# A change to a kernel

A Trainium2 kernel in raw Bass. Each change is traced through the code before it is run; then its result is given, and at the end why.

## The inputs

From the reference program:

~~~python
kernel_name = 'mk_gnn_preln_d4_gnn_r32_7f8534'
~~~

The reference program's inputs, by name, type and shape:

~~~text
x: float32 [3125, 256]
src: int32 [50000]
dst: int32 [50000]
edge_weight: float32 [50000]
L0_gnn_eps: float32 [1]
L0_gnn_W1: float32 [256, 256]
L0_gnn_b1: float32 [256]
L0_gnn_g1: float32 [256]
L0_gnn_be1: float32 [256]
L0_gnn_W2: float32 [256, 256]
L0_gnn_b2: float32 [256]
L0_gnn_g2: float32 [256]
L0_gnn_be2: float32 [256]
L1_gnn_W1: float32 [256, 256]
L1_gnn_b1: float32 [256]
L1_gnn_W2: float32 [512, 256]
L1_gnn_b2: float32 [256]
L1_gnn_Wl: float32 [512, 256]
L1_gnn_bl: float32 [256]
L1_gnn_root_idx: int32 [128]
L2_gnn_W: float32 [256, 256]
L2_gnn_b: float32 [256]
L3_gnn_W1: float32 [256, 1024]
L3_gnn_att_src1: float32 [4, 256]
L3_gnn_att_dst1: float32 [4, 256]
L3_gnn_b1: float32 [1024]
L3_gnn_gn_w: float32 [1024]
L3_gnn_gn_b: float32 [1024]
L3_gnn_gn_ms: float32 [1024]
L3_gnn_W2: float32 [1024, 256]
L3_gnn_att_src2: float32 [1, 256]
L3_gnn_att_dst2: float32 [1, 256]
L3_gnn_b2: float32 [256]
~~~

## The kernel

This version passes the check below. Parts that the changes do not touch are left out, as marked.

~~~python
from contextlib import ExitStack
import concourse.bass as bass
from concourse import mybir
ALU = mybir.AluOpType
ACT = mybir.ActivationFunctionType
F32 = mybir.dt.float32
BF16 = mybir.dt.bfloat16
I32 = mybir.dt.int32
U32 = mybir.dt.uint32
U16 = mybir.dt.uint16
AX_X = mybir.AxisListType.X
N = 3125
Q = 125
NB = N // Q
D = 256
KT = D // 128
E = 50000
EC = E // Q
HEADS = 4
WIDE = HEADS * D
CT = WIDE // 128
ROWS = NB * 128
SC = 8
NSC = EC // SC
EA = 4
ECC = EC // EA
ZQ = 4
ZR = 25
KB = SC // 4
TRASH = ROWS * N
HALF = [(0, 13), (13, 12)]
COLS = [nj * Q for j0, nj in HALF]
CHUNKS = [[(0, 4 * Q), (4 * Q, 4 * Q), (8 * Q, 4 * Q), (12 * Q, Q)], [(0, 4 * Q), (4 * Q, 4 * Q), (8 * Q, 4 * Q)]]
MGROUPS = [[(0, 4), (4, 4), (8, 4), (12, 1)], [(0, 4), (4, 4), (8, 4)]]
PAIRS_OF = [[(b, min(2, nj - b)) for b in range(0, nj, 2)] for j0, nj in HALF]
SIZES = [4, 4, 4, 4, 4, 2, 2, 1]
PG = [(sum(SIZES[:g]), SIZES[g]) for g in range(len(SIZES))]
PARTS = 5
PB = NB // PARTS
PW = PB * Q
LCHUNKS = [(0, 3 * Q), (3 * Q, 2 * Q)]
PUNITS = [(g, part) for g in range(len(SIZES)) for part in range(PARTS)]
LAYERS = 6
TS = 3
CS = 3
STEPS = 2 * HEADS
LCR = 6
HCR = 6
TR = 4
YR = 6
LATER = 2
LN_EPS = 1e-5
BN_EPS = 1e-5
ROUND = 12582912.0
CREDIT = 2
class Chain:
    def __init__(self, eng, sem):
        self.eng, self.sem, self.n, self.iv, self.per = eng, sem, 0, None, 0
    def value(self):
        return self.n if self.iv is None else self.iv * self.per + self.n
    def mark(self, ins):
        self.n += 1
        ins.then_inc(self.sem, 1)
    def join(self, but=0):
        self.eng.wait_ge(self.sem, self.value() - but)
    def __call__(self, ins):
        self.mark(ins)
        self.join()
    def loop(self, trips, per):
        with self.eng.Fori(0, trips) as iv:
            n0 = self.n
            self.iv, self.per = iv, per
            yield iv
            assert self.n - n0 == per, (self.n - n0, per)
        self.iv = None
        self.n = n0 + per * trips
def gnn_stack(nc, x, src, dst, edge_weight, eps0, W01, b01, g01, be01, W02, b02, g02, be02,
              W11, b11, W12, b12, Wl1, bl1, root_idx, W2, b2, W31, as31, ad31, b31, gnw, gnb, gnms,
              W32, as32, ad32, b32, out):
    with ExitStack() as ctx:
        sems = {}
        def S(name):
            if name not in sems:
                sems[name] = ctx.enter_context(nc.semaphore(name))
            return sems[name]
        def sb(name, shape, dt=F32):
            return ctx.enter_context(nc.sbuf_tensor(name, shape, dt))
        pairs = nc.dram_tensor("pairs", (TRASH + SC * 128, 2), F32, kind="Internal").ap()
        wt_d = nc.dram_tensor("wt_d", (NB, 128, N), F32, kind="Internal").ap()
        ct_d = nc.dram_tensor("ct_d", (NB, 128, N), U16, kind="Internal").ap()
        uv_d = [nc.dram_tensor(f"uv{s}_d", (HEADS + 1, 2, COLS[s]), F32, kind="Internal").ap() for s in range(2)]
        wide_d = nc.dram_tensor("wide_d", (128, CT, N), F32, kind="Internal").ap()
        x_d = nc.dram_tensor("x_d", (Q, NB * D), F32, kind="Internal").ap()
        pair_rows = pairs[0:TRASH, :].rearrange("(i p c) t -> i p c t", p=128, c=N)
        X = sb("X", [128, NB, D])
        H = sb("H", [128, NB, D])
        B = sb("B", [128, NB * D])
        Fb = sb("Fb", [128, KT * N])
        R = sb("R", [128, 4 * N])
        PT = sb("PT", [128, 4 * 4 * Q])
        Bn = B[:, :].rearrange("p (j f) -> p j f", f=D)
        F = Fb[:, :].rearrange("p (k n) -> p k n", k=KT)
        G = R[:, 0:2 * N].rearrange("p (k n) -> p k n", k=KT)
        Xf, Hf = [t[:, :, :].rearrange("p j f -> p (j f)") for t in (X, H)]
        LW = COLS[0]
        HW = LW // 2 + 1
        PR = [R[:, s * 8 * PW:(s + 1) * 8 * PW].rearrange("p (m n t) -> p m n t", m=4, t=2) for s in range(2)]
        WSTF = [R[:, 16 * PW:20 * PW], B[:, 2816:2816 + 4 * PW]]
        CSTF = [PT[:, 0:2 * PW], B[:, 0:2 * PW]]
        WST = [t.rearrange("p (b c) -> p b c", b=PB) for t in WSTF]
        CST = [t.bitcast(U16).rearrange("p (b c) -> p b c", b=PB) for t in CSTF]
        aggL = R[:, 0:2 * LW].rearrange("p (k c) -> p k c", k=KT)
        C16 = [R[:, 2 * LW + s * HW:2 * LW + (s + 1) * HW].bitcast(U16) for s in range(CS)]
        TL = [R[:, 2 * N + s * LW:2 * N + (s + 1) * LW] for s in range(TS)]
# ... lines 115 to 118 left out
        LC = [R[:, TR * LW + s * HW:TR * LW + (s + 1) * HW].bitcast(U16) for s in range(LCR)]
        TT = [R[:, s * LW:(s + 1) * LW] for s in range(TR)]
        UV = [[t[:, 0:2 * LW], t[:, 2 * LW:2 * N]] for t in (Hf, B)]
        LCH = [B[:, s * HW:(s + 1) * HW].bitcast(U16) for s in range(HCR)]
# ... lines 123 to 131 left out
        NYC = len(CHUNKS[0]) + len(CHUNKS[1])
# ... lines 133 to 135 left out
        den_of = [denB if k % 2 else (PT[:, 0:LW] if k % 4 else Xf[:, 2 * LW:3 * LW]) for k in range(STEPS)]\
# ... lines 137 to 143 left out
        ident = sb("ident", [128, 128])
        ones = sb("ones", [128, 128])
# ... lines 146 to 167 left out
        dcol = sb("dcol", [128, HALF[0][1]])
# ... lines 169 to 175 left out
        CW = EA * Q
# ... lines 177 to 203 left out
        W = SC * Q
        TRI = R[0:Q, M0:M0 + CW]
        TW = [R[0:Q, M0 + CW + i * (W // 2):M0 + CW + (i + 1) * (W // 2)].bitcast(BF16) for i in range(SC)]
# ... lines 207 to 209 left out
        ps = ctx.enter_context(nc.psum_tensor("ps", [128, 8, 512], F32))
        block = ctx.enter_context(nc.Block())
        NCH = [(n0, min(4 * Q, N - n0)) for n0 in range(0, N, 4 * Q)]
        JP = [(j, min(2, NB - j)) for j in range(0, NB, 2)]
        CB = [(j, min(4, NB - j)) for j in range(0, NB, 4)]
        QG = [(k, j, nj) for j, nj in CB for k in range(KT)]
        WSLOT = [(c % 2) * 4096 if c < len(NCH) - 1 else 8192 for c in range(len(NCH))]
        WSEM = [f"wide_in{c % 2}" if c < len(NCH) - 1 else "wide_in_last" for c in range(len(NCH))]
        NL0, NTR = 4 * len(PUNITS), PB * len(PUNITS)
        def items(k):
            layer, h = divmod(k, 2)
            if layer:
                return [("out", b0, nb) for b0, nb in PAIRS_OF[h]]
            nc_ = len(CHUNKS[h])
            seq = []
            for c in range(nc_ + 1):
                if c < nc_:
                    seq += [("mid", c, co) for co in range(KT)]
                if c:
                    seq += [("bn", b0, nb) for b0, nb in PAIRS_OF[h] if 4 * (c - 1) <= b0 < 4 * c]
            return seq
        AUX = [("w2T", None)] + [("root1", None), ("rootr1", None)]
        PLAN = [[[] for j in range(NB)] for k in range(LAYERS + 1)]
        PLAN[0][NB - 1] = [1]
        PLAN[1][0] = [2]
        for k in range(LAYERS):
            at = 1 if k + 1 < 4 else 2
            for it in items(k):
                AUX.append((it, k))
                PLAN[k + 1][min(at, NB - 1)].append(len(AUX) - 1)
                at += 1
            if k == 1:
                AUX.append(("rootr2", None))
                PLAN[2][at].append(len(AUX) - 1)
        NAUX = len(AUX)
        MID = {}
# ... lines 246 to 248 left out
        FIRST = [min(i for i, (it, kk) in enumerate(AUX) if kk == k) for k in range(LAYERS)]
        LAST = [max(i for i, (it, kk) in enumerate(AUX) if kk == k) for k in range(LAYERS)]
        EVA = [sum(4 if i % 2 == 0 else 3 for i in range(k)) for k in range(LAYERS + 1)]
        EVD = [3 * k for k in range(LAYERS + 1)]
# ... lines 253 to 259 left out
        def bank_of(f, c):
            return (f * 3 + c, 0) if c < 3 else (6, f * Q)
        def ev_acts(k):
            return 4 if k % 2 == 0 else 3
        def results(k):
            half = k % 2
            if k >= STEPS:
                return 1 + len(PAIRS_OF[half])
            return 1 + 3 * len(CHUNKS[half]) + (len(MGROUPS[half]) + 1 if k < STEPS - 2 else 0)
        PRE = [len(MGROUPS[0]) + 1, len(MGROUPS[1]) + 1]
        aux0 = [sum(PRE) + sum(results(i) for i in range(k)) for k in range(STEPS)]
        pre2 = aux0[-1] + results(STEPS - 1)
        aux0 += [pre2 + sum(PRE), pre2 + sum(PRE) + results(STEPS)]
        YN = STEPS // 2 * KT * NYC
        def yn(k, c, co):
            return (k // 2) * KT * NYC + (k % 2) * KT * len(CHUNKS[0]) + c * KT + co
        EVS = [7, 6]
        ev0 = [sum(EVS[i % 2] for i in range(k)) for k in range(STEPS + 3)]
        LNP = [(0, 0, NB), (1, 0, NB)] + [(l,) + HALF[h] for l in (2, 3) for h in range(2)]
        LNAT = 9
        def lnpart(l, half):
            return l if l < 2 else 2 * l - 2 + half
        NCHH = [(HALF[h][0] * Q + o, w) for h in range(2) for o, w in CHUNKS[h]]
        colb = sb("colb", [128, 2 * KT])
        @block.sync
        def _(sp):
            sp.dma_start(dst_i, dst.rearrange("(c k) -> c k", k=CW)).then_inc(S("dst_in"), 16)
            sp.dma_start(src_i, src.rearrange("(c k) -> c k", k=CW)).then_inc(S("src_in"), 16)
            sp.dma_start(wgt_c, edge_weight.rearrange("(c k) -> c k", k=CW)).then_inc(S("wgt_in"), 16)
            sp.dma_start(X[0:Q, :, :], x.rearrange("(j p) f -> p j f", p=Q)).then_inc(S("x_in"), 16)
            sp.wait_ge(S("zero_made"), 1)
            flat = pairs[0:TRASH, :].rearrange("(i p r c) t -> i p r (c t)", p=128, r=ZR, c=N // ZR)
# ... lines 292 to 294 left out
            for i in range(NB + ZQ):
                if i >= ZQ:
                    sp.wait_ge(S(f"zeroed{i % ZQ}"), 16 * (i // ZQ))
                    sp.sem_inc(S("zero_ok"), 1)
                if i < NB:
                    sp.dma_start(flat[i], zero).then_inc(S(f"zeroed{i % ZQ}"), 16)
# ... lines 301 to 319 left out
            def pair_load(i):
                g, part = PUNITS[i]
                j0, nb = PG[g]
                if part == 0:
                    windows = sp.value_load(rneed[0:1, g:g + 1], min_val=1, max_val=NSC)
                    sp.wait_ge(S("rounds_done"), windows)
                    sp.sem_inc(S("pairs_begun"), 1)
                if i >= 2:
                    sp.wait_ge(S("l0_pe"), 4 * (i - 1))
# ... lines 329 to 351 left out
            for q in range(4 * NB, 6 * NB):
                k, j = divmod(q, NB)
                c0, w = HALF[k % 2][0] * Q, COLS[k % 2]
                n = q - 4 * NB
                if n >= CS:
                    sp.wait_ge(S("cast"), n - CS + 1)
                sp.dma_start(C16[n % CS][:, 0:w], ct_d[j, :, c0:c0 + w]).then_inc(S(f"c16_in{n % CS}"), 16)
            def lc_load(r, j, half):
                sp.dma_start(LC[r % LCR][:, 0:COLS[half]], ct_d[j, :, HALF[half][0] * Q:HALF[half][0] * Q + COLS[half]])\
                    .then_inc(S(f"lc_in{r % LCR}"), 16)
            def uv_rows(n, row, half, set_):
                nj = HALF[half][1]
                sp.wait_ge(S("uvr_made"), n + 1)
                sp.dma_start(uv_d[half][row].rearrange("t (j q) -> (t j) q", q=Q), uvr[0:2 * nj, :])\
                    .then_inc(S("uv_out"), 16)
                sp.wait_ge(S("uv_out"), 16 * (n + 1))
                sp.dma_start(UV[set_][half], uv_d[half][row].rearrange("t c -> (t c)").partition_broadcast(128))\
                    .then_inc(S(f"uv_in{half}"), 16)
            def y_store(k, c, co):
                n = yn(k, c, co)
                o, w = CHUNKS[k % 2][c]
                o += HALF[k % 2][0] * Q
                sp.wait_ge(S("y_made"), n + 1)
                sp.dma_start(wide_d[:, (k // 2) * KT + co, o:o + w], yT[:, n % YR, 0:w]).then_inc(S(f"y_out{n % YR}"), 16)
            def result_out(p, i):
                y0 = 1 + len(CHUNKS[p % 2])
                if y0 <= i < y0 + 2 * len(CHUNKS[p % 2]):
                    y_store(p, (i - y0) // KT, (i - y0) % KT)
                if i == results(p) - 1 and p < STEPS - 2:
                    uv_rows(p + 2, p // 2 + 1, p % 2, 0)
            sp.wait_ge(S("l12_pe"), 6 * NB)
# ... lines 383 to 391 left out
            for q in range(STEPS * NB):
                k, j = divmod(q, NB)
                if q < LCR:
                    sp.wait_ge(S("l3_max"), 2 * NB - LCR + q + 1)
# ... lines 396 to 400 left out
                if q == LCR - 1:
                    uv_rows(1, 0, 1, 0)
                if j >= LCR and k >= 1:
                    result_out(k - 1, j - LCR - 2 - LATER)
                if j == NB - 1 and k >= 1:
                    for m in range(1, LCR + 1):
                        result_out(k - 1, NB - 1 + m - LCR - 2 - LATER)
            for i in range(results(STEPS - 1)):
                result_out(STEPS - 1, i)
            for s in range(YR):
                sp.wait_ge(S(f"y_out{s}"), 16 * len(range(s, YN, YR)))
            for c in [0, 1, len(NCH) - 1] + list(range(2, len(NCH) - 1)):
                n0, nn = NCH[c]
                if c == 0:
                    sp.wait_ge(S("l3_pe"), STEPS * NB)
                    sp.wait_ge(S("l3_den"), STEPS * NB)
                    sp.wait_ge(S("l3_t"), STEPS * NB)
                if 2 <= c < len(NCH) - 1:
                    sp.wait_ge(S("ring_pe"), base["z3"] + 4 * (c - 1))
                slot = R[:, WSLOT[c]:WSLOT[c] + CT * nn].rearrange("p (t n) -> p t n", t=CT)
                sp.dma_start(slot, wide_d[:, :, n0:n0 + nn]).then_inc(S(WSEM[c]), 16)
            sp.dma_start(Xf[0:Q, :], x_d[:, :]).then_inc(S("x_back"), 16)
            sp.wait_ge(S("hmax"), 2 * NB)
            sp.wait_ge(S("ring_pe"), base["z3"] + NB)
            for r in range(LCR):
                lc_load(NB * (STEPS + 2) + r, r, 0)
            uv_rows(STEPS, HEADS, 0, 1)
            uv_rows(STEPS + 1, HEADS, 1, 1)
            for q in range(STEPS * NB + LCR, (STEPS + 2) * NB):
                k, j = divmod(q, NB)
                sp.wait_ge(S("l3_t"), q - LCR + 1)
                lc_load(2 * NB + q, j, k % 2)
# ... lines 433 to 438 left out
        def _(pool):
            g = nc.gpsimd
            link = Chain(pool, S("pool_chain"))
            link(g.memset(ident[:, :], 0.0))
            g.affine_select(out=ident[:, :], in_=ident[:, :], compare_op=ALU.not_equal, fill=1.0, base=0,
                            pattern=[[-1, 128]], channel_multiplier=1).then_inc(S("ident_made"), 1)
            link(g.memset(TRI, 1.0))
# ... lines 446 to 448 left out
            g.iota(node[:, :], pattern=[[Q, NB]], base=0, channel_multiplier=1,
                   allow_small_or_imprecise_dtypes=True).then_inc(S("pool_consts"), 1)
            g.iota(tnum[0:1, :], pattern=[[1, NSC]], base=1, channel_multiplier=0,
                   allow_small_or_imprecise_dtypes=True).then_inc(S("pool_consts"), 1)
            g.iota(iota, pattern=[[1, 4 * Q]], base=0, channel_multiplier=0,
                   allow_small_or_imprecise_dtypes=True).then_inc(S("pool_consts"), 1)
            pool.wait_ge(S("zero_tail"), 16)
            pool.wait_ge(S("need_made"), 1)
            for t in range(NSC):
                pool.wait_ge(S("merged"), t + 1)
                if t < NSC // 3:
                    blocks = pool.value_load(bneed[0:1, t:t + 1], min_val=1, max_val=NB)
                    pool.wait_ge(S("zero_ok"), blocks)
                    pool.sem_inc(S("rounds_begun"), 1)
                elif t == NSC // 3:
                    pool.wait_ge(S("zero_ok"), NB)
                if t:
                    pool.wait_ge(S(f"scattered{(t - 1) % 2}"), 16 * SC * ((t + 1) // 2))
                    pool.sem_inc(S("rounds_done"), 1)
                for i in range(SC):
                    c = t * SC + i
                    pool.indirect_dma_start(pairs, bass.IndirectOffsetOnAxis(ap=key_u[:, c:c + 1], axis=0),
                                            val[:, c, :], None, compute_op=ALU.add).then_inc(S(f"scattered{t % 2}"), 16)
            pool.wait_ge(S(f"scattered{(NSC - 1) % 2}"), 16 * SC * (NSC // 2))
            pool.sem_inc(S("rounds_done"), 1)
            def hc_load(r):
                half = r % 2
                pool.dma_start(LCH[r % HCR][:, 0:COLS[half]],
                             ct_d[r // 2, :, HALF[half][0] * Q:HALF[half][0] * Q + COLS[half]])\
                    .then_inc(S(f"hc_in{r % HCR}"), 16)
            pool.wait_ge(S("l3_pe"), STEPS * NB)
# ... lines 480 to 484 left out
        def _(pe):
            mm = nc.tensor.matmul
            def ring_wait(name, n):
                if n >= 4 or (n == 0 and base[name]):
                    pe.wait_ge(S("ring_ev"), base[name] + max(n - 3, 0))
            def features_group(n, node_major, k, j, nj):
                for m in range(nj):
                    last = tr(ps[:, n % 4, m * Q:(m + 1) * Q], node_major[0:Q, j + m, k * 128:(k + 1) * 128],
                              ident[0:Q, 0:Q])
                last.then_inc(S("ring_pe"), 1)
            def feature_product(name, w, inp, ready=None):
                n = 0
                for m, (n0, nn) in enumerate(NCH):
                    if ready:
                        pe.wait_ge(S(ready), KT * (m + 1))
                    for c in range(KT):
                        ring_wait(name, n)
                        for k in range(KT):
                            last = mm(ps[:, n % 4, 0:nn], w[:, k, c * 128:(c + 1) * 128], inp[:, k, n0:n0 + nn],
                                      start=k == 0, stop=k == KT - 1)
                        last.then_inc(S("ring_pe"), 1)
                        n += 1
            def to_nodes(name, feat, ready):
                for n, (j, nj) in enumerate(JP):
                    pe.wait_ge(S(ready), KT * ((j + nj - 1) // 4 + 1))
                    ring_wait(name, n)
                    for m in range(nj):
                        for k in range(KT):
                            last = tr(ps[0:Q, n % 4, m * D + k * 128:m * D + (k + 1) * 128],
                                      feat[:, k, (j + m) * Q:(j + m + 1) * Q], ident[:, :])
                    last.then_inc(S("ring_pe"), 1)
# ... lines 516 to 518 left out
            tr(ps[0:1, 7, 0:ECC], bmax[0:ECC, 0:1], ident[0:ECC, 0:ECC])
            tr(ps[0:1, 7, ECC:2 * ECC], bmin[0:ECC, 0:1], ident[0:ECC, 0:ECC]).then_inc(S("needT"), 1)
            pe.wait_ge(S("key_made"), 1)
            pe.wait_ge(S("wgt_in"), 16)
# ... lines 523 to 529 left out
            def key_rows(t):
                if t >= 2:
                    pe.wait_ge(S("same_made"), SC * (t - 1))
                for c in range(SC):
                    k = key[:, t * SC + c:t * SC + c + 1]
                    last = tr(ps[0:Q, (t % 2) * 2 + c // 4, c % 4 * Q:(c % 4 + 1) * Q], k.to_broadcast([Q, Q]),
                              ident[0:Q, 0:Q])
                last.then_inc(S("rows_made"), 1)
            def sums(t):
                if t >= 2:
                    pe.wait_ge(S("merged"), t - 1)
                for c0 in range(SC):
                    pe.wait_ge(S("same_made"), SC * t + c0 + 1)
                    for c in range(c0, SC):
                        last = mm(ps[0:Q, 4 + t % 2, c * 4:(c + 1) * 4], TW[c0][:, c * Q:(c + 1) * Q],
                                  vals[:, t * SC + c0, :], start=c0 == 0 and c == 0, stop=c0 == c, skip_group_check=True)
                    last.then_inc(S("same_used"), 1)
# ... lines 547 to 690 left out
            def score_columns(j0, nj):
                for j in range(j0, j0 + nj):
                    for k in range(KT):
                        last = mm(ps[0:Q, 6, j * 2 * HEADS:(j + 1) * 2 * HEADS], F[:, k, j * Q:(j + 1) * Q],
                                  va[:, k, :], start=k == 0, stop=k == KT - 1)
                return last
            pe.wait_ge(S("aux_dve"), NAUX)
            pe.wait_ge(S("vsq_made"), 1)
            for k in range(KT):
                last = mm(ps[:, 7, 0:HEADS], ones[:, :], vsq[:, k, :], start=k == 0, stop=k == KT - 1)
            for k in range(CT):
                last = mm(ps[:, 7, HEADS:HEADS + 1], ones[:, :], vsb[:, k:k + 1], start=k == 0, stop=k == CT - 1,
                          skip_group_check=True)
            last.then_inc(S("norms_pe"), 1)
            for n, (k, j, nj) in enumerate(QG):
# ... lines 706 to 708 left out
                features_group(n, Bn, k, j, nj)
                if k == KT - 1 and n >= 2 * KT:
                    pe.wait_ge(S("ring_ev"), base["h5"] + n + 1 - 2 * KT)
                    score_columns(*CB[n // KT - 2])
# ... lines 713 to 716 left out
            pe.wait_ge(S("kb_made"), 1)
            def aux_bank(a, two, first):
                n = a - 1 if two and not first else a
                if n > 0:
                    pe.wait_ge(S("aux_free"), n)
                return 6 + a % 2 if two else 7
            def max_columns(half, g, bank):
                b0, nb = MGROUPS[half][g]
                for b in range(nb):
                    last = tr(ps[0:Q, bank, b * Q:(b + 1) * Q],
                                               macc[half][0:Q, (b0 + b) * Q:(b0 + b + 1) * Q], ident[0:Q, 0:Q])
                last.then_inc(S("aux_full"), 1)
            def uv_columns(n, half, bank):
                nj = HALF[half][1]
                pe.wait_ge(S("uv_made"), n + 1)
                tr(ps[0:2 * nj, bank, 0:Q], uvc[0:Q, 0:2 * nj], ident[0:Q, 0:Q])\
                    .then_inc(S("aux_full"), 1)
            def prelude(a0, sem, n0):
                a = a0
                for half in range(2):
                    for g in range(len(MGROUPS[half])):
                        bank = aux_bank(a, True, a == a0)
                        if g == 0:
                            pe.wait_ge(S(sem), NB * (half + 1) if sem == "l3_max" else 2 * NB)
                        max_columns(half, g, bank)
                        a += 1
                    uv_columns(n0 + half, half, aux_bank(a, True, False))
                    a += 1
            def den_columns(p, bank):
                j0, nj = HALF[p % 2]
                pe.wait_ge(S("l3_den"), NB * (p + 1))
                for b in range(nj):
                    last = mm(ps[0:Q, bank, b:b + 1], den_of[p][0:Q, b * Q:(b + 1) * Q], ones[0:Q, 0:1],
                              start=True, stop=True, skip_group_check=True)
                last.then_inc(S("aux_full"), 1)
            def den_row(p, c, bank):
                o, w = CHUNKS[p % 2][c]
                if c == 0:
                    pe.wait_ge(S("den_inverted"), p + 1)
                for b in range(o // Q, (o + w) // Q):
                    last = tr(ps[:, bank, b * Q - o:(b + 1) * Q - o], dcol[0:Q, b:b + 1].to_broadcast([Q, 128]),
                              ident[0:Q, 0:Q])
                last.then_inc(S("aux_full"), 1)
            def project(p, c, co, bank):
                o, w = CHUNKS[p % 2][c]
                if c == 0 and co == 0:
                    pe.wait_ge(S("agg_ev"), ev0[p + 1])
                m = (p // 2) * D + co * 128
                for f in range(KT):
                    last = mm(ps[:, bank, 0:w], w31[:, f, m:m + 128], aggT[0][:, f, o:o + w], start=f == 0, stop=f == KT - 1)
                last.then_inc(S("aux_full"), 1)
            def result(p, i, two=False):
                if not 0 <= i < results(p):
                    return
                y0 = 1 + len(CHUNKS[p % 2])
                m0 = y0 + 2 * len(CHUNKS[p % 2])
# ... lines 773 to 779 left out
                elif i < results(p) - 1:
                    if i == m0:
                        pe.wait_ge(S("l3_max"), 2 * NB + NB * (p + 1))
                    max_columns(p % 2, i - m0, bank)
                else:
                    uv_columns(p + 2, p % 2, bank)
            def unit(q, rows):
                k, j = divmod(q, NB)
                half = k % 2
                pe.wait_ge(S("l3_t"), q + 1)
                for f in range(KT):
                    for c, (o, w) in enumerate(CHUNKS[half]):
                        bank, at = bank_of(f, c)
                        if j == 0 and k not in (0, STEPS) and bank < 6:
                            pe.wait_ge(S("agg_ev"), ev0[k - 1] + bank + 1)
                        if j == 0 and bank == 6 and f == 0:
                            pe.wait_ge(S("aux_free"), sum(PRE) if k == 0 else aux0[k - 1] if k < STEPS else aux0[k])
                        last = mm(ps[:, bank, at:at + w], rows[0:Q, j, f * 128:(f + 1) * 128], TT[q % TR][0:Q, o:o + w],
                                  start=j == 0 and at == 0, stop=j == NB - 1, skip_group_check=c == 3)
                last.then_inc(S("l3_pe"), 1)
            prelude(0, "l3_max", 0)
            for q in range(STEPS * NB):
                unit(q, Bn)
                if q >= NB:
                    result(q // NB - 1, q % NB - 2)
            for i in range(results(STEPS - 1)):
                result(STEPS - 1, i, True)
            pe.wait_ge(S("agg_ev"), ev0[STEPS])
            pe.wait_ge(S("aux_free"), pre2)
            pe.wait_ge(S("v2_made"), 1)
            n = 0
            for c, (n0, nn) in enumerate(NCH):
                pe.wait_ge(S("wide_norm"), CT * (c + 1))
                slot = R[:, WSLOT[c]:WSLOT[c] + CT * nn].rearrange("p (t n) -> p t n", t=CT)
                for b in range(nn // Q):
                    ring_wait("z3", n)
                    for t in range(CT):
                        last = mm(ps[0:Q, n % 4, 0:D + 2], slot[:, t, b * Q:(b + 1) * Q], w32[:, t, :],
                                  start=t == 0, stop=t == CT - 1)
                    last.then_inc(S("ring_pe"), 1)
                    n += 1
            pe.wait_ge(S("ring_ev"), base["z3"] + NB)
            def out_pair(p, n, bank):
                b0, nb = PAIRS_OF[p % 2][n]
                if n == 0:
                    pe.wait_ge(S("agg_ev"), ev0[p + 1])
                for m in range(nb):
                    for f in range(KT):
                        last = tr(ps[0:Q, bank, m * D + f * 128:m * D + (f + 1) * 128],
                                                   aggT[1][:, f, (b0 + m) * Q:(b0 + m + 1) * Q], ident[:, :])
                last.then_inc(S("aux_full"), 1)
            def out_result(p, i, two=False):
                if not 0 <= i < results(p):
                    return
                bank = aux_bank(aux0[p] + i, two, i == 0)
                if i == 0:
                    den_columns(p, bank)
                else:
                    out_pair(p, i - 1, bank)
# ... lines 839 to 843 left out
            for i in range(results(STEPS + 1)):
                out_result(STEPS + 1, i, True)
        @block.scalar
        def _(act):
            a = nc.scalar.activation
            act.wait_ge(S("edgeT"), 1)
            a(wgt.rearrange("p (c i) -> p i c", i=EA), ps[0:Q, 5, 0:EC].rearrange("p (i c) -> p i c", i=EA), ACT.Copy)\
                .then_inc(S("edges_laid"), 1)
            def normalise(l, half, dst):
                p = lnpart(l, half)
                act.wait_ge(S("ln_var"), p + 1)
                j0, nj = LNP[p][1:]
                a(lns[0:Q, 4, j0:j0 + nj], lns[0:Q, 3, j0:j0 + nj], ACT.Sqrt).then_inc(S("ln_std"), 1)
                act.wait_ge(S("ln_aff"), p + 1)
                for j in range(j0, j0 + nj):
                    a(dst[0:Q, j, :], X[0:Q, j, :], ACT.Relu,
                      scale=lns[0:Q, 4, j:j + 1], bias=lns[0:Q, 5, j:j + 1]).then_inc(S("ln_done"), 1)
            normalise(0, 0, H)
            act.wait_ge(S("stage_clear"), 1)
            def plane_store(i):
                g, part = PUNITS[i]
                j0, nb = PG[g]
                s = i % 2
                act.wait_ge(S("tr_ev"), PB * (i + 1))
                bb = part * PB
                act.dma_start(wt_d[bb:bb + PB, :, j0 * Q:(j0 + nb) * Q].rearrange("b p c -> p b c"),
                              WST[s][:, :, 0:nb * Q]).then_inc(S(f"w_st{s}"), 16)
                with nc.allow_non_contiguous_dma(reason="columns of a block"):
                    act.dma_start(ct_d[bb:bb + PB, :, j0 * Q:(j0 + nb) * Q].rearrange("b p c -> p b c"),
                                  CST[s][:, :, 0:nb * Q]).then_inc(S(f"c_st{s}"), 16)
            for i, (g, part) in enumerate(PUNITS):
# ... lines 875 to 879 left out
                for b in range(PB):
                    n = PB * i + b
                    act.wait_ge(S("tr_pe"), n + 1)
                    a(WST[s][0:Q, b, 0:nb * Q], ps[0:Q, 4 + 2 * (n % 2), 0:nb * Q], ACT.Copy)
                    a(CST[s][0:Q, b, 0:nb * Q], ps[0:Q, 5 + 2 * (n % 2), 0:nb * Q], ACT.Copy).then_inc(S("tr_ev"), 1)
                    if b == 0 and i:
                        plane_store(i - 1)
# ... lines 887 to 909 left out
            def evac_f0(k):
# ... lines 911 to 913 left out
                for c, (o, w) in enumerate(CHUNKS[k % 2]):
                    if c < 3:
# ... lines 916 to 918 left out
                        else:
                            a(dst, src_, ACT.Copy).then_inc(S("evA"), 1)
                    elif k // 2 == 1:
                        for f in range(KT):
                            last = a(aggL[:, f, o:o + w], ps[:, 6, f * Q:(f + 1) * Q], ACT.Identity, bias=colb[:, f:f + 1])
                        last.then_inc(S("evA"), 1)
                    else:
                        a(aggL[:, :, o:o + w], ps[:, 6, 0:KT * Q].rearrange("p (k q) -> p k q", k=KT), ACT.Copy)\
                            .then_inc(S("evA"), 1)
            for k in range(1, 4):
# ... lines 929 to 931 left out
            for q in range(4 * NB, 6 * NB):
                n = q - 4 * NB
                k, j = divmod(q, NB)
                w = COLS[k % 2]
                act.wait_ge(S(f"c16_in{n % CS}"), 16 * (n // CS + 1))
                act.wait_ge(S("l12_pe"), q - TS + 1)
                if n >= TS:
                    act.wait_ge(S("cn_made"), n - TS + 1)
                a(TL[q % TS][0:Q, 0:w], C16[n % CS][0:Q, 0:w], ACT.Copy).then_inc(S("cast"), 1)
                if j == 2:
                    evac_f0(k - 1)
# ... lines 943 to 950 left out
            def exp_unit(q):
                k, j = divmod(q, NB)
                w = COLS[k % 2]
                act.wait_ge(S("l3_a"), q + 1)
                t = TT[q % TR][0:Q, 0:w]
                s2 = asc[0:Q, 2, (k // 2) * NB + j:(k // 2) * NB + j + 1] if k < STEPS else asb[0:Q, 2, j:j + 1]
                a(t, t, ACT.Exp, bias=s2).then_inc(S("l3_exp"), 1)
            def evac_step(k, dst):
                act.wait_ge(S("l3_pe"), (k + 1) * NB)
                if 1 <= k < STEPS:
                    act.wait_ge(S("aux_full"), aux0[k - 1] + 1 + 3 * len(CHUNKS[(k - 1) % 2]))
                if k == STEPS + 1:
                    act.wait_ge(S("aux_full"), aux0[k])
                for f in range(KT):
                    for c, (o, w) in enumerate(CHUNKS[k % 2][0:3]):
                        a(dst[:, f, o:o + w], ps[:, bank_of(f, c)[0], 0:w], ACT.Copy).then_inc(S("agg_ev"), 1)
                if k % 2 == 0:
                    a(dst[:, :, 12 * Q:13 * Q], ps[:, 6, 0:KT * Q].rearrange("p (k q) -> p k q", k=KT), ACT.Copy)\
                        .then_inc(S("agg_ev"), 1)
            for q in range(STEPS * NB):
                exp_unit(q)
                if q >= NB and q % NB == 2:
                    evac_step(q // NB - 1, aggT[0])
            evac_step(STEPS - 1, aggT[0])
            act.wait_ge(S("gn_var"), 1)
            a(aff[:, 1, :], aff[:, 0, :], ACT.Sqrt).then_inc(S("gn_std"), 1)
            act.wait_ge(S("gn_aff"), 1)
            def wide_normalise(c, n0, nn):
                act.wait_ge(S(WSEM[c]), 16 * (c // 2 + 1) if c < len(NCH) - 1 else 16)
                slot = R[:, WSLOT[c]:WSLOT[c] + CT * nn].rearrange("p (t n) -> p t n", t=CT)
                for t in range(CT):
                    a(slot[:, t, :], slot[:, t, :], ACT.Relu, scale=aff[:, 2, t:t + 1], bias=aff[:, 3, t:t + 1])\
                        .then_inc(S("wide_norm"), 1)
            def wide_evac(n):
                act.wait_ge(S("ring_pe"), base["z3"] + n + 1)
                a(H[0:Q, n, :], ps[0:Q, n % 4, 0:D], ACT.Copy)
                a(asb[0:Q, 0, n:n + 1], ps[0:Q, n % 4, D:D + 1], ACT.Identity, scale=kb[0:Q, 0, HEADS:HEADS + 1],
                  bias=small[0:Q, 1:2])
                a(ald[0:Q, n, 0:2], ps[0:Q, n % 4, D:D + 2], ACT.Copy).then_inc(S("ring_ev"), 1)
            for c, (n0, nn) in enumerate(NCH):
                wide_normalise(c, n0, nn)
# ... lines 992 to 1001 left out
        def _(dve):
# ... lines 1003 to 1009 left out
            for t in WSTF + CSTF[1:]:
                link.mark(v_.memset(t[96:128, :], 0.0))
            v_.memset(PT[96:128, :], 0.0).then_inc(S("stage_clear"), 1)
            v_.memset(ones[:, :], 1.0).then_inc(S("ones_made"), 1)
            def block_of(out_, in_i, tmp):
                link(cp(out_, in_i))
                link(ts(tmp, out_, 1.0 / Q, 0.5 / Q - 0.5, ALU.mult, ALU.add))
                link(ts(tmp, tmp, ROUND, None, ALU.add))
                link(ts(tmp, tmp, ROUND, None, ALU.subtract))
# ... lines 1019 to 1078 left out
            def stats_of(j):
                v_.bn_stats(st[0:Q, j, :], X[0:Q, j, :]).then_inc(S("ln_st"), 1)
            def ln_scale(l, half, fold=False):
                p = lnpart(l, half)
                j0, nj = LNP[p][1:]
                L = [lns[0:Q, k, j0:j0 + nj] for k in range(6)]
# ... lines 1085 to 1099 left out
            for t in range(NSC):
# ... lines 1101 to 1117 left out
                if t == 5 + NB:
# ... lines 1119 to 1124 left out
                    link.join()
                    ts(epsI[0:Q, :], ident[0:Q, 0:Q], small[0:Q, 5:6], None, ALU.mult).then_inc(S("eps_made"), 1)
            merged(NSC - 1)
            dve.wait_ge(S("merged"), NSC)
            seen = 0
            for i, (g, part) in enumerate(PUNITS):
# ... lines 1131 to 1133 left out
                for m in range(nb):
                    b = j0 + m - part * PB
                    if 0 <= b < PB:
                        dg = rows[0:Q, m, b * Q:(b + 1) * Q, 1]
                        tt(dg, dg, ident[0:Q, 0:Q], ALU.add).then_inc(S("diag"), 1)
                        seen += 1
                for c, (o, w) in enumerate(LCHUNKS):
# ... lines 1141 to 1190 left out
            def root_row(src_, leaky):
                if leaky:
                    link(ts(small[:, 26:28], src_, 0.01, None, ALU.mult))
                    link(tt(rootc[:, :], small[:, 26:28], src_, ALU.max))
                else:
                    link(cp(rootc[:, :], src_))
                for k in range(KT):
                    link.mark(ts(rootb[:, k, :], ones[:, 0:Q], rootc[:, k:k + 1], None, ALU.mult))
                link.join()
                dve.sem_inc(S("rootb"), 1)
# ... lines 1201 to 1276 left out
            def count_tile(q):
# ... lines 1278 to 1283 left out
                if j0 <= j < j0 + nj:
                    dg = t[:, (j - j0) * Q:(j - j0 + 1) * Q]
                    tt(dg, dg, ident[0:Q, 0:Q], ALU.subtract).then_inc(S("minus"), 1)
                    dve.wait_ge(S("minus"), j + 1)
                c = cn[h][0:Q, 0:w]
# ... lines 1289 to 1338 left out
            link(tt(vsb, ab[:, 0, :], ab[:, 2, :], ALU.mult))
            dve.sem_inc(S("vsq_made"), 1)
            ln_scale(3, 1)
            dve.wait_ge(S("norms_pe"), 1)
# ... lines 1343 to 1347 left out
            link.mark(ts(kb[:, 3, :], kb[:, 1, :], -2.0 + 4e-6, None, ALU.mult))
            link(v_.reciprocal(kb[:, 0, :], kb[:, 2, :]))
            dve.sem_inc(S("kb_made"), 1)
            for n, (k, j, nj) in enumerate(QG):
                dve.wait_ge(S("ring_pe"), base["h5"] + n + 1)
# ... lines 1353 to 1360 left out
            dve.wait_ge(S("ald_made"), 1)
            def max_unit(t, dst, score, first, done, name):
                if first:
                    ts(dst, t, score, None, ALU.min).then_inc(S(name), 1)
                else:
                    dve.wait_ge(S(name), done)
                    stt(dst, t, score, dst, ALU.min, ALU.max).then_inc(S(name), 1)
            def max_out(a, half, g, adc, hd, bank):
# ... lines 1369 to 1371 left out
                v_.tensor_reduce(out=mcol[0:Q, 0, b0:b0 + nb], in_=ps[0:Q, bank, 0:nb * Q].rearrange("p (b q) -> p b q", q=Q),
                                 axis=AX_X, op=ALU.max).then_inc(S("aux_free"), 1)
                if b0 + nb < nj:
                    return
                dve.wait_ge(S("aux_free"), a + 1)
                m0, m1 = mcol[0:Q, 0, 0:nj], mcol[0:Q, 1, 0:nj]
                link(ts(m0, m0, kb[0:Q, 2, hd:hd + 1], kb[0:Q, 3, hd:hd + 1], ALU.mult, ALU.add))
# ... lines 1379 to 1381 left out
                link(stt(uvc[0:Q, nj:2 * nj], adc, 0.2, m1, ALU.mult, ALU.subtract))
                dve.sem_inc(S("uv_made"), 1)
            def uv_out(a, n, half, bank):
                nj = HALF[half][1]
                dve.wait_ge(S("aux_full"), a + 1)
                if n:
                    dve.wait_ge(S("uv_out"), 16 * n)
                cp(uvr[0:2 * nj, :], ps[0:2 * nj, bank, 0:Q]).then_inc(S("aux_free"), 1)
                dve.wait_ge(S("aux_free"), a + 1)
                dve.sem_inc(S("uvr_made"), 1)
            def ad_of(h, half):
                j0, nj = HALF[half]
                return ald[0:Q, j0:j0 + nj, h]
            def prelude_half(a, n, half, adc, hd):
                for g in range(len(MGROUPS[half])):
                    max_out(a + g, half, g, adc, hd, 6 + (a + g) % 2)
                g = len(MGROUPS[half])
                uv_out(a + g, n, half, 6 + (a + g) % 2)
            def den_inverse(a, p, bank):
                nj = HALF[p % 2][1]
                dve.wait_ge(S("aux_full"), a + 1)
                v_.reciprocal(dcol[0:Q, 0:nj], ps[0:Q, bank, 0:nj]).then_inc(S("aux_free"), 1)
                dve.wait_ge(S("aux_free"), a + 1)
                dve.sem_inc(S("den_inverted"), 1)
            def den_row_out(a, o, w, bank):
                dve.wait_ge(S("aux_full"), a + 1)
                cp(rden[:, o:o + w], ps[:, bank, 0:w]).then_inc(S("aux_free"), 1)
            def y_out(a, k, c, co, bank):
                n = yn(k, c, co)
                o, w = CHUNKS[k % 2][c]
                dve.wait_ge(S("aux_full"), a + 1)
                dve.wait_ge(S("aux_free"), a)
                if n >= YR:
                    dve.wait_ge(S(f"y_out{n % YR}"), 16 * (n // YR))
                    dve.wait_ge(S("gst_made"), n - YR + 1)
                tt(yT[:, n % YR, 0:w], ps[:, bank, 0:w], rden[:, o:o + w], ALU.mult).then_inc(S("aux_free"), 1)
                dve.wait_ge(S("aux_free"), a + 1)
                dve.sem_inc(S("y_made"), 1)
                v_.bn_stats(gst[:, (k // 2) * KT + co, (k % 2) * len(CHUNKS[0]) + c, :], yT[:, n % YR, 0:w])\
                    .then_inc(S("gst_made"), 1)
            def result_in(p, i, two=False):
                if not 0 <= i < results(p):
                    return
                a = aux0[p] + i
                y0 = 1 + len(CHUNKS[p % 2])
                m0 = y0 + 2 * len(CHUNKS[p % 2])
                bank = 6 + a % 2 if two else 7
                if i == 0:
                    den_inverse(a, p, bank)
                elif i < y0:
                    o, w = CHUNKS[p % 2][i - 1]
                    den_row_out(a, o, w, bank)
                elif i < m0:
                    y_out(a, p, (i - y0) // KT, (i - y0) % KT, bank)
                elif i < results(p) - 1:
                    max_out(a, p % 2, i - m0, ad_of(p // 2 + 1, p % 2), p // 2 + 1, bank)
                else:
                    uv_out(a, p + 2, p % 2, bank)
            def den_add(q):
                k, j = divmod(q, NB)
                w = COLS[k % 2]
                dve.wait_ge(S("l3_t"), q + 1)
                d, t = den_of[k][0:Q, 0:w], TT[q % TR][0:Q, 0:w]
                if j:
                    dve.wait_ge(S("l3_den"), q)
                    tt(d, d, t, ALU.add).then_inc(S("l3_den"), 1)
                else:
                    if q == 0:
                        dve.wait_ge(S("x_out"), 16)
                    p = k - 2 if k % 2 else k - 4
                    if p >= 0:
                        dve.wait_ge(S("aux_full"), aux0[p] + len(CHUNKS[p % 2]))
                    cp(d, t).then_inc(S("l3_den"), 1)
            def score(q):
                k, j = divmod(q, NB)
                half, w = k % 2, COLS[k % 2]
                u = UV[k // STEPS][half]
                s8 = asc[0:Q, 1, (k // 2) * NB + j:(k // 2) * NB + j + 1] if k < STEPS else asb[0:Q, 1, j:j + 1]
                if q >= TR:
                    dve.wait_ge(S("l3_pe"), q - TR + 1)
                    dve.wait_ge(S("l3_den"), q - TR + 1)
                if j == 0:
                    dve.wait_ge(S(f"uv_in{half}"), 16 * (k // 2 + 1))
                stt(TT[q % TR][0:Q, 0:w], u[0:Q, 0:w], s8, u[0:Q, w:2 * w], ALU.add, ALU.max).then_inc(S("l3_a"), 1)
            def weights(q):
                k, j = divmod(q, NB)
                half, w = k % 2, COLS[k % 2]
                r = 2 * NB + q
                t, lc = TT[q % TR][0:Q, 0:w], LC[r % LCR][0:Q, 0:w]
                dve.wait_ge(S(f"lc_in{r % LCR}"), 16 * (r // LCR + 1))
                if k < STEPS - 2:
                    max_unit(lc, macc[half][0:Q, :], asc[0:Q, 0, (k // 2 + 1) * NB + j:(k // 2 + 1) * NB + j + 1],
                             j == 0, r, "l3_max")
                dve.wait_ge(S("l3_exp"), q + 1)
                stt(t, t, 1.0, lc, ALU.min, ALU.mult).then_inc(S("l3_t"), 1)
            def attention(q0, q1, beside):
                score(q0)
                score(q0 + 1)
                for q in range(q0, q1):
                    if q + 2 < q1:
                        score(q + 2)
                    if q > q0:
                        den_add(q - 1)
                    weights(q)
                    beside(q)
                den_add(q1 - 1)
            for r in range(2 * NB):
                half, j = divmod(r, NB)
                dve.wait_ge(S(f"lc_in{r % LCR}"), 16 * (r // LCR + 1))
                max_unit(LC[r % LCR][0:Q, 0:COLS[half]], macc[half][0:Q, :], asc[0:Q, 0, j:j + 1], j == 0, r, "l3_max")
                if r == NB + 3:
                    prelude_half(0, 0, 0, ad_of(0, 0), 0)
            prelude_half(PRE[0], 1, 1, ad_of(0, 1), 0)
            def results_in(q):
                k, j = divmod(q, NB)
                if k:
                    result_in(k - 1, j - 2 - LATER)
            attention(0, STEPS * NB, results_in)
            for i in range(results(STEPS - 1)):
                result_in(STEPS - 1, i, True)
            dve.wait_ge(S("gst_made"), YN)
            for t in range(CT):
# ... lines 1504 to 1513 left out
            dve.wait_ge(S("gn_std"), 1)
            link(v_.reciprocal(aff[:, 1, :], aff[:, 1, :]))
            link(tt(aff[:, 2, :], aff[:, 1, :], colw[:, 1, :], ALU.mult))
            link(tt(aff[:, 4, :], aff[:, 4, :], aff[:, 2, :], ALU.mult))
            tt(aff[:, 3, :], colw[:, 2, :], aff[:, 4, :], ALU.subtract).then_inc(S("gn_aff"), 1)
            for r in range(2 * NB):
                n, half = divmod(r, 2)
                if half == 0:
                    dve.wait_ge(S("ring_ev"), base["z3"] + n + 1)
                dve.wait_ge(S(f"hc_in{r % HCR}"), 16 * (r // HCR + 1))
                max_unit(LCH[r % HCR][0:Q, 0:COLS[half]], macc[half][0:Q, :], asb[0:Q, 0, n:n + 1], n == 0, r - 1, "hmax")
            dve.wait_ge(S("hmax"), 2 * NB)
            link.mark(ts(asb[0:Q, 1, :], ald[0:Q, :, 0], 0.8, None, ALU.mult))
# ... lines 1527 to 1529 left out
            def out_in(p, i, two=False):
# ... lines 1531 to 1536 left out
                if i == 0:
                    v_.reciprocal(dcol[0:Q, 0:nj], ps[0:Q, bank, 0:nj]).then_inc(S("aux_free"), 1)
                    dve.wait_ge(S("aux_free"), a + 1)
                    return
                b0, nb = PAIRS_OF[p % 2][i - 1]
# ... lines 1542 to 1547 left out
                dve.sem_inc(S("aux_free"), 1)
            def outs_in(q):
                k, j = divmod(q, NB)
                if k == STEPS and j == 8:
                    dve.wait_ge(S("x_back"), 16)
                    link(tt(X[0:Q, :, :], X[0:Q, :, :], bcs[0:Q, 4, :].unsqueeze(1).to_broadcast([Q, NB, D]), ALU.add))
                if k == STEPS + 1:
                    out_in(STEPS, j - 2 - LATER)
# ... lines 1556 to 1558 left out
_INS = ["x", "src", "dst", "edge_weight", "L0_gnn_eps", "L0_gnn_W1", "L0_gnn_b1", "L0_gnn_g1", "L0_gnn_be1",
# ... lines 1560 to 1563 left out
def kernel(**inputs):
# ... lines 1565 to 1570 left out
    for name in _INS:
        a = _np.ascontiguousarray(inputs[name])
        arrays["in_" + name] = a
        args.append(nc.dram_tensor("in_" + name, a.shape, _mybir.dt.from_np(a.dtype), kind="ExternalInput").ap())
    args.append(nc.dram_tensor("out_0", (N, D), F32, kind="ExternalOutput").ap())
# ... lines 1576 to 1579 left out
~~~

## The check

Each version is built for the chip and then run in the instruction-level simulator with its race detector on. The run must end, and the outputs must be finite and agree with the reference within bounds. A version can fail by a data race, a semaphore race, a deadlock, NaN or inf, wrong values, a read of memory that it has not written, or a refusal by the build. The simulator fills memory that was never written with NaN and refuses most reads of bytes that still belong to an earlier tile. The race detector takes semaphore waits and drains, with what follows from them, as order. Queue order serves between TensorE's matmuls and transposes, except in the row-tile case below; on another engine it does not order a compute instruction's write after an earlier compute instruction's read, whatever the distance. It also counts as data races, when nothing orders them, two engines on one PSUM bank and 32-partition quadrant, reads included; two matmuls from different row tiles of one tiling mode into one bank and quadrant; and two Pool instructions in which different Q7 cores both read or both write the same 16 partitions, the cores being counted from each operand's start partition. A wait on an engine's compute instruction covers its earlier compute instructions. Most reads of SBUF or PSUM bytes last written under another tensor's name are refused, padding included.

## Change 1, to the kernel above

~~~diff
--- before.py
+++ after.py
@@ -273,6 +273,15 @@
         YN = STEPS // 2 * KT * NYC
         def yn(k, c, co):
             return (k // 2) * KT * NYC + (k % 2) * KT * len(CHUNKS[0]) + c * KT + co
+        DPE = STEPS - 2
+        DQ = [(2, 0, 2 * Q), (3, 1, 0)]
+        DW = [(8 * Q, COLS[0]), (0, 0)]
+        denQ = PT[:, LW:LW + 3 * Q]
+        def den_span(k):
+            return DW[k % 2] if k < DPE else (0, COLS[k % 2])
+        def den_adds(q):
+            k, j = divmod(q, NB)
+            return sum(NB for i in range(k) if den_span(i)[1]) + (j if k < STEPS + 2 and den_span(k)[1] else 0)
         EVS = [7, 6]
         ev0 = [sum(EVS[i % 2] for i in range(k)) for k in range(STEPS + 3)]
         LNP = [(0, 0, NB), (1, 0, NB)] + [(l,) + HALF[h] for l in (2, 3) for h in range(2)]
@@ -413,7 +422,7 @@
                 n0, nn = NCH[c]
                 if c == 0:
                     sp.wait_ge(S("l3_pe"), STEPS * NB)
-                    sp.wait_ge(S("l3_den"), STEPS * NB)
+                    sp.wait_ge(S("l3_den"), den_adds(STEPS * NB))
                     sp.wait_ge(S("l3_t"), STEPS * NB)
                 if 2 <= c < len(NCH) - 1:
                     sp.wait_ge(S("ring_pe"), base["z3"] + 4 * (c - 1))
@@ -744,10 +753,16 @@
                     a += 1
             def den_columns(p, bank):
                 j0, nj = HALF[p % 2]
-                pe.wait_ge(S("l3_den"), NB * (p + 1))
-                for b in range(nj):
+                d0, d1 = den_span(p)
+                if d1:
+                    pe.wait_ge(S("l3_den"), den_adds(NB * (p + 1)))
+                for b in range(d0 // Q, d1 // Q):
                     last = mm(ps[0:Q, bank, b:b + 1], den_of[p][0:Q, b * Q:(b + 1) * Q], ones[0:Q, 0:1],
                               start=True, stop=True, skip_group_check=True)
+                if p < DPE:
+                    pe.wait_ge(S("den_out"), p + 1)
+                    for i in range(DQ[p % 2][0]):
+                        last = tr(ps[0:Q, bank, (i + 1) * 128:(i + 2) * 128], denQ[:, i * Q:(i + 1) * Q], ident[:, :])
                 last.then_inc(S("aux_full"), 1)
             def den_row(p, c, bank):
                 o, w = CHUNKS[p % 2][c]
@@ -796,6 +811,14 @@
                             pe.wait_ge(S("aux_free"), sum(PRE) if k == 0 else aux0[k - 1] if k < STEPS else aux0[k])
                         last = mm(ps[:, bank, at:at + w], rows[0:Q, j, f * 128:(f + 1) * 128], TT[q % TR][0:Q, o:o + w],
                                   start=j == 0 and at == 0, stop=j == NB - 1, skip_group_check=c == 3)
+                if k < DPE:
+                    if j == 0 and k:
+                        pe.wait_ge(S("den_out"), k)
+                    nb, first, at = DQ[half]
+                    for c in range(4):
+                        last = mm(ps[c * 32:(c + 1) * 32, 6, at:at + nb * Q], ones[0:Q, 0:32],
+                                  TT[q % TR][0:Q, c * nb * Q:(c + 1) * nb * Q],
+                                  start=j == 0 and first == 1, stop=j == NB - 1, skip_group_check=True)
                 last.then_inc(S("l3_pe"), 1)
             prelude(0, "l3_max", 0)
             for q in range(STEPS * NB):
@@ -967,6 +990,9 @@
                 if k % 2 == 0:
                     a(dst[:, :, 12 * Q:13 * Q], ps[:, 6, 0:KT * Q].rearrange("p (k q) -> p k q", k=KT), ACT.Copy)\
                         .then_inc(S("agg_ev"), 1)
+                if k < DPE:
+                    nb, first, at = DQ[k % 2]
+                    a(denQ[:, 0:nb * Q], ps[:, 6, at:at + nb * Q], ACT.Copy).then_inc(S("den_out"), 1)
             for q in range(STEPS * NB):
                 exp_unit(q)
                 if q >= NB and q % NB == 2:
@@ -1399,8 +1425,17 @@
                 uv_out(a + g, n, half, 6 + (a + g) % 2)
             def den_inverse(a, p, bank):
                 nj = HALF[p % 2][1]
+                d0, d1 = den_span(p)
                 dve.wait_ge(S("aux_full"), a + 1)
-                v_.reciprocal(dcol[0:Q, 0:nj], ps[0:Q, bank, 0:nj]).then_inc(S("aux_free"), 1)
+                if p < DPE:
+                    nb = DQ[p % 2][0]
+                    if d1:
+                        link.mark(v_.reciprocal(dcol[0:Q, d0 // Q:d1 // Q], ps[0:Q, bank, d0 // Q:d1 // Q]))
+                    link(v_.reciprocal(dcol[0:Q, 0:4 * nb].rearrange("p (c i) -> p i c", i=nb),
+                                       ps[0:Q, bank, 128:128 * (nb + 1)].rearrange("p (i c r) -> p i c r", i=nb, c=4)[:, :, :, 0]))
+                    dve.sem_inc(S("aux_free"), 1)
+                else:
+                    v_.reciprocal(dcol[0:Q, 0:nj], ps[0:Q, bank, 0:nj]).then_inc(S("aux_free"), 1)
                 dve.wait_ge(S("aux_free"), a + 1)
                 dve.sem_inc(S("den_inverted"), 1)
             def den_row_out(a, o, w, bank):
@@ -1439,11 +1474,14 @@
                     uv_out(a, p + 2, p % 2, bank)
             def den_add(q):
                 k, j = divmod(q, NB)
-                w = COLS[k % 2]
+                d0, d1 = den_span(k)
+                if not d1:
+                    return
+                n = den_adds(q)
                 dve.wait_ge(S("l3_t"), q + 1)
-                d, t = den_of[k][0:Q, 0:w], TT[q % TR][0:Q, 0:w]
+                d, t = den_of[k][0:Q, d0:d1], TT[q % TR][0:Q, d0:d1]
                 if j:
-                    dve.wait_ge(S("l3_den"), q)
+                    dve.wait_ge(S("l3_den"), n)
                     tt(d, d, t, ALU.add).then_inc(S("l3_den"), 1)
                 else:
                     if q == 0:
@@ -1459,7 +1497,8 @@
                 s8 = asc[0:Q, 1, (k // 2) * NB + j:(k // 2) * NB + j + 1] if k < STEPS else asb[0:Q, 1, j:j + 1]
                 if q >= TR:
                     dve.wait_ge(S("l3_pe"), q - TR + 1)
-                    dve.wait_ge(S("l3_den"), q - TR + 1)
+                    if den_adds(q - TR + 1):
+                        dve.wait_ge(S("l3_den"), den_adds(q - TR + 1))
                 if j == 0:
                     dve.wait_ge(S(f"uv_in{half}"), 16 * (k // 2 + 1))
                 stt(TT[q % TR][0:Q, 0:w], u[0:Q, 0:w], s8, u[0:Q, w:2 * w], ALU.add, ALU.max).then_inc(S("l3_a"), 1)
~~~

### Trace

**Step 1. Hunks in order.**
- Hunk 1 adds constants: `DPE` = 6, `DQ`, `DW`, `denQ` (PT columns 1625 to 2000), `den_span` and `den_adds`.
- Hunk 2: SP's `l3_den` wait before the wide loads becomes `den_adds(200)`.
- Hunk 3: PE `den_columns` sums fewer blocks for p < 6 and adds transposes of `denQ` behind `den_out`.
- Hunk 4: PE `unit` adds four 32-column matmuls into bank 6, and a `den_out` wait at j = 0.
- Hunk 5: ACT `evac_step` adds a copy from bank 6 to `denQ`, incrementing `den_out`.
- Hunk 6: DVE `den_inverse` takes two reciprocals for p < 6.
- Hunks 7 and 8: DVE `den_add` and `score` use the shorter span and the new counts.

**Step 2. Geometry.** `COLS` is 1625 and 1500. For an even step nb = 2: quadrant c takes TT columns 250c to 250c+250, which is blocks 0 to 7, and DVE keeps 1000 to 1625, blocks 8 to 12. For an odd step nb = 3: quadrant c takes 375 columns, 1500 in all, so DVE adds nothing. `denQ` ends at 1625 + 375 = 2000, and `PT` is 4·4·125 = 2000 wide. In bounds.

**Step 3. Operands of the new matmuls.** The stationary operand is `ones[0:Q, 0:32]`, the moving one 250 or 375 columns, and outputs start at partitions 0, 32, 64 and 96, the legal column tiles. Bank 6 columns are 250 to 500 (even) or 0 to 375 (odd), below 512. All four start at row 0 with K = 125, so there is one row tile. Nothing illegal appears.

**Step 4. Do the written bits survive within a step?** For an even k at j = 0, the matmul f = 0, c = 3 has `at == 0`, so start is true and it clears bank 6 in all four quadrants. The f = 1 piece at 125 and the den pieces at 250 then find clear bits and overwrite. The Trainium skill's PSUM page gives this: only the first group in a bank and quadrant clears, and the others use disjoint columns. For an odd k each c starts in its own quadrant, and no agg piece uses bank 6. Sums are right if nothing else touches the bank.

**Step 5. Who reads bank 6, and when?** ACT `evac_step(k)` waits `l3_pe` ≥ 25(k+1). It copies banks 0, 1, 2, 3, 4, 5 in that order, each incrementing `agg_ev`. On even k it copies bank 6 columns 0 to 250. Last comes the new `a(denQ[:, 0:nb * Q], ps[:, 6, at:at + nb * Q], ACT.Copy).then_inc(S("den_out"), 1)`. PE must not write bank 6 for step k+1 until that read ends.

**Step 6. Handover 0 → 1.** Unit 25 (k = 1, j = 0) has no c = 3 chunk, since the odd half has three. Its first write to bank 6 is the den matmul, behind `pe.wait_ge(S("den_out"), k)` with k = 1. That wait covers ACT's den read and its earlier agg read of bank 6. Ordered.

**Step 7. Handover 1 → 2.** Unit 50 has k = 2, j = 0. In the f = 0 loop:
- c = 0 waits `agg_ev` ≥ ev0[1] + 1 = 8.
- c = 1 waits 9, and c = 2 waits 10.
- c = 3 is bank 6, at = 0. `bank < 6` is false, so there is no `agg_ev` wait. It waits `aux_free` ≥ aux0[1], then issues the matmul with start true into bank 6 across all quadrants.

The `den_out` wait for k = 2 stands after the whole f/c loop, just before the den matmuls. It is too late for this write.

What has ACT finished at `agg_ev` = 10? Step 0 gave 7, so 10 is step 1's third copy, bank 2. Still to come are banks 3, 4 and 5 and then the read of bank 6 columns 0 to 375. The matmul at columns 0 to 125 overlaps those columns directly.

**Step 8. Does another wait close it?** Could `aux_free` ≥ aux0[1] imply the read? aux0[1] is sum(PRE) + results(0), all of it results of step 0; step 1's den transposes start at aux index aux0[1], beyond that count. Could `l3_t` ≥ 51 imply it? DVE `weights(50)` needs `l3_exp` ≥ 51, which is `exp_unit(50)`, while ACT reaches `evac_step(1)` only after `exp_unit(52)`. PE's f = 0 waits then pull ACT only as far as the third copy. PE's own earlier instructions wait at most for `den_out` 1. So nothing orders ACT's read of bank 6 before PE's write. It is also an engine pair on one bank and quadrant, which that same page names as a collision without hardware arbitration.

**Step 9. Later handovers.** k = 4 repeats step 7. k = 6 is worse: `k < DPE` is false there, so no `den_out` wait occurs at all before bank 6 is cleared. k = 3 and k = 5 are guarded as in step 6.

**Step 10. Hang?** `den_out` ≥ 2 at unit 50 needs `exp_unit(52)`, hence `score(52)`. DVE issues that before `weights(50)`, needing `l3_pe` ≥ 49 and `den_adds(49)` = 25. `evac_step(1)` also needs `aux_full` ≥ aux0[0] + 1 + 12, results of step 0 that PE sent during units 25 to 49. No cycle shows.

**Step 11. `denQ` reuse and inverse.** `evac_step(k)` waits for step k−1's den and y results on `aux_full` before rewriting `denQ`, so the earlier transposes are done. Transposes land at bank columns 128 to 512 at most, output [125, 128] from [128, 125]. All 128 `denQ` partitions are written, as all four quadrants are. The reciprocal reads r = 0 of each 32 and writes block c·nb + i, matching step 2. `link` waits on both reciprocals before `sem_inc`. Lines 137 to 143, which may place more in PT, and part of `result` are left out.

**Step 12. Counts.** `den_adds(50)` = 25 since step 1 adds nothing; `den_adds(200)` = 25·(3+2) = 125, equal to the increments of steps 0, 2, 4, 6 and 7. `score` skips zero counts. These agree.

**Step 13. Forecast.** The fault met first is unit 50's f = 0, c = 3 matmul into bank 6 against ACT's den copy of step 1. The missing order holds on every schedule. Wrong denominators could follow from the clobbered columns, but the race detector should report the unordered accesses first. A data race is expected.

Verdict before the run: it fails with a data race (chance of passing: 4 in 100).

### Result

The version failed with a data race.

~~~text
PsumBankConflict: PSUM bank conflict (core 0): PE WRITE(ps) and the earlier Activation READ(ps) both use PSUM bank 6, partitions 0-31, and nothing orders them: the earlier instruction is Activation instruction #787 and engine PE is only synchronized with Activation instructions through #783.
Prior Instruction I-15296 : ACT Activation out=[dt.float32@PT_set+1625:[[2000, 128], [1, 375]]] in=[dt.float32@ps_set+3072:[[4096, 128], [1, 375]], 0, 1, 0] func=ActivationFunctionType.Copy  update:S[den_out]++1
Current Instruction I-11088 :  PE Matmult wait:S[aux_free]>=27 out=[dt.float32@ps_set+3072:[[4096, 128], [1, 125]]] in=[dt.float32@R_set+4750:[[12500, 125], [1, 125]], dt.float32@B_set:[[6400, 125], [1, 128]]] start_tensor_calc=True stop_tensor_calc=False tile_size=(128, 128) tile_position=(0, 0) 
~~~

## Trying a fix

Steps 7 and 8 found this: `aux_free` 27 is `aux0[1]`, Activation #783 is the third `agg_ev` copy, and #787 is the `denQ` copy. Step 9's k = 4 and 6 need the same wait, placed before the bank 6 start and capped at `DPE`.

~~~diff
--- before.py
+++ after.py
@@ -810,4 +810,6 @@
                         if j == 0 and bank == 6 and f == 0:
                             pe.wait_ge(S("aux_free"), sum(PRE) if k == 0 else aux0[k - 1] if k < STEPS else aux0[k])
+                            if k:
+                                pe.wait_ge(S("den_out"), min(k, DPE))
                         last = mm(ps[:, bank, at:at + w], rows[0:Q, j, f * 128:(f + 1) * 128], TT[q % TR][0:Q, o:o + w],
                                   start=j == 0 and at == 0, stop=j == NB - 1, skip_group_check=c == 3)
~~~

Before each even step after step 0, PE waits until the preceding `denQ` read has ended; the waits are 2, 4, 6 and 6, and six increments exist. ACT reaches `evac_step(1)` after `exp_unit(52)`, which needs only earlier PE units, and the `aux_full` it needs was sent during step 1, so no cycle appears. Odd steps keep their guard. The left-out uses of `PT` and the later steps are the remaining risk, a small one. Chance of passing: 87 in 100.

The patched version passed the check.

The pass confirms that the added `den_out` wait orders the bank 6 handover at k = 2, 4 and 6 without a hang. The patched version was not run on a chip. The patch cures the fault and keeps the change. The wait stands after the f = 0 matmuls into banks 0, 1 and 2, so it guards the first write to bank 6 and not the start of the step. The waits of f = 1 on banks 3, 4 and 5 now come after the whole odd-step evacuation, so that overlap is given up. At k = 8 the wait is for a count already reached.

## Why change 1 failed

The deciding rule is that two engines may not use one PSUM bank and quadrant without an order between them, reads included. It is in the check and in the Trainium skill's PSUM page. Before the change an odd step left bank 6 unused for aggregation: its half has three chunks, so no ACT read of it needed guarding.

A chip would be exposed too: the page gives `PSUM_COLLISION` and wrong reads on overlap, and a late read would take overwritten sums (not run).

The trace in hindsight. The forecast was right. Steps 7 and 8 decided it, and step 9 named the same hole at k = 4 and at k = 6; the patched version waits in both cases. Three slips changed nothing. Step 1 gives `den_inverse` two reciprocals for every p < 6, but an odd step takes one. Step 2 holds only for k < `DPE`, as steps 6 and 7 keep the full DVE sum. Step 8 counts `sum(PRE)`, the nine groups of the prelude, among the results of step 0. The passing result bears out step 10 on a hang and, for the simulator, the start flags of step 4 and the `denQ` layout of step 11. Step 11 left open PT users in lines that were left out; the pass shows no clash there.

To carry over. When a change adds a late reader of a PSUM bank that was idle in that phase, find the first next-phase write to the bank in issue order, here the aggregation matmul ahead of the new ones. Where the two share a quadrant, check that a wait which covers the read, on the reader's own semaphore or on one that follows from it, comes before that write, including in the first phase after the feature is switched off.
